# Wavelet mixing, causal attention and expert-choice mixture-of-experts feed-forward over image tokens

A Trainium2 kernel in raw Bass, and a series of changes to it. Each change is traced through the code, then its result is given.

The first phase takes 32 images through a software pipeline in which the `emit` of each engine but sync handles several images at different stages. A search on the vector and tensor engines then selects 1028 tokens for each of eight experts. The second phase runs each expert job as three chunks: gpsimd gathers rows into `yg`, the tensor engine multiplies with high and low weight parts, the scalar engine applies the activation and the gate, and gpsimd scatters rows into `out_rows` by accumulation. `place` computes the gather indices of coming jobs in between, through PSUM. Counting semaphores, awaited at absolute values, order all engines and buffers.

## The inputs

The reference program's inputs, by name, type and shape:

~~~text
x: float32 [32, 256, 256, 1]
cls_tok: float32 [1, 1, 256]
L0_tok_Wa: float32 [1024, 1]
L0_tok_ba: float32 [1]
L0_tok_Wd1: float32 [3072, 3]
L0_tok_bd1: float32 [3]
L0_tok_Wd2: float32 [12288, 3]
L0_tok_bd2: float32 [3]
L0_tok_Wd3: float32 [49152, 3]
L0_tok_bd3: float32 [3]
L0_attn_R: float32 [256, 256]
L0_ffn_gate_w: float32 [8, 256]
L0_ffn_ln_gamma: float32 [256]
L0_ffn_ln_beta: float32 [256]
L0_ffn_fc1s: float32 [8, 1024, 256]
L0_ffn_b1s: float32 [8, 1024]
L0_ffn_fc2s: float32 [8, 256, 1024]
L0_ffn_b2s: float32 [8, 256]
~~~

## The kernel

This version passes the check below. Parts that the changes do not touch are left out, as marked.

~~~python
from contextlib import ExitStack
import concourse.bass as bass
from concourse import mybir
ALU = mybir.AluOpType
ACT = mybir.ActivationFunctionType
AX_X = mybir.AxisListType.X
F32 = mybir.dt.float32
F32R = mybir.dt.float32r
BF16 = mybir.dt.bfloat16
F16 = mybir.dt.float16
I32 = mybir.dt.int32
P = 128
NB = 32
NH = 2
D = 256
NT = 257
NE = 8
NF = 1024
KTOK = NB * NT // NE
NJ = 10
CG = 8
DG = D + NE
LEAF = 4
SLOTS = [P] * 8 + [KTOK - 8 * P]
CHUNKS = [(0, 3), (3, 6), (6, 9)]
TAIL_W = sum(SLOTS[6:])
EPS = 1e-5
MASKED = -1.0e9
PARTS = ((0, 0), (0, 1), (1, 0))
TESTS = 13
BITS = 26
CONST = {}
# ... lines 33 to 38 left out
NCONST = _at
def build_program(nc, x, cls_tok, Wa, ba, Wd1, bd1, Wd2, bd2, Wd3, bd3, R, gate_w, gate_wT, gamma, beta,
                  fc1T, b1, fc2T, b2, b2T, const, out, debug=None):
    ctx = ExitStack()
    with ctx:
        def sb(name, shape, dt=F32):
            return ctx.enter_context(nc.sbuf_tensor(name, shape, dt))
        def sem(name):
            return ctx.enter_context(nc.semaphore(name))
        rows = nc.dram_tensor("rows", [NB * NT, DG], F32).ap()
        out_rows = out.rearrange("b t d -> (b t) d")
        bank = [ctx.enter_context(nc.psum_tensor(f"bank{i}", [P, 512], F32)) for i in range(8)]
# ... lines 51 to 53 left out
        RB = [{1: [bank[3 * h + k][:, 0:384] for k in range(3)], 3: [bank[3 * h + k][:, 384:480] for k in range(3)],
               2: [bank[6][:, 0:192], bank[6][:, 192:384], bank[7][:, 0:192]]} for h in range(NH)]
        RA = [bank[3 * h][:, 480:512] for h in range(NH)]
        C = sb("C", [P, NCONST])
        def cst(name):
            return C[:, CONST[name][0]:CONST[name][1]]
# ... lines 60 to 70 left out
        GL = sb("GL", [P, NB, NH, NE])
        GM = sb("GM", [P, NB, NH, NE])
        sd0 = sb("sd0", [P, NB, NH])
        dm = sb("dm", [P, NB, NH])
        GV = sb("GV", [P, NH, 2, 4, NB])
        V = sb("V", [P, 2, NT])
# ... lines 77 to 95 left out
        TB = sb("TB", [P, 2, NT + 3], BF16)
# ... lines 97 to 99 left out
        SM = sb("SM", [P, 9, 3])
# ... lines 101 to 115 left out
        def sb(name, shape, dt=F32):
            return phase.enter_context(nc.sbuf_tensor(name, shape, dt))
        BIG = sb("BIG", [P, NB * NH * D])
        XS = BIG[:, :].rearrange("p (h g b c) -> p h g b c", h=NH, b=NB, c=CG)
        ARENA = sb("ARENA", [P, 10816])
        a = [0]
        def cut(n):
            a[0] += n
            assert a[0] <= 10816, a[0]
            return ARENA[:, a[0] - n:a[0]]
        WP = cut(NH * D * NJ).rearrange("p (h c j) -> p h c j", h=NH, c=D)
# ... lines 127 to 136 left out
        Q = [cut(NH * D).rearrange("p (h c) -> p h c", h=NH) for _ in range(2)]
        Ex = [cut(NH * DG).rearrange("p (h c) -> p h c", h=NH) for _ in range(4)]
        ERT = [cut(2 * D).rearrange("p (c t) -> p c t", c=2) for _ in range(2)]
        PTS = [cut(384) for _ in range(2)]
        U = [cut(NH * DG).rearrange("p (h c) -> p h c", h=NH) for _ in range(2)]
# ... lines 142 to 147 left out
        ET = [sb(f"ET{i}", [P, 2, NT]) for i in range(2)]
# ... lines 149 to 151 left out
        ST = [sb(f"ST{i}", [P, 16]) for i in range(2)]
# ... lines 153 to 158 left out
        TUG = sb("TUG", [P, NB, NH, NE])
        TEG = sb("TEG", [P, NB, NH, NE])
        TST = sb("TST", [P, NB + 4, 16])
        LM = sb("LM", [CG * NJ, NB, CG])
# ... lines 163 to 168 left out
        CX = sb("CX", [P, DG])
# ... lines 170 to 176 left out
        WH = [[ctx.enter_context(nc.sbuf_tensor(f"w{l}{'hl'[i]}{eh}", [P, k, n], F32R)) for i in range(2)]
              for l, k, n in ((1, 2, NF), (2, 8, D)) for eh in range(2)]
        w1s, w2s = WH[0:2], WH[2:4]
        hT = [[ctx.enter_context(nc.sbuf_tensor(f"h{'hl'[i]}{p}", [P, 8, 384], F32R)) for i in range(2)]
              for p in range(2)]
        yT = [None, None]
        yT[0] = ctx.enter_context(nc.sbuf_tensor("yh", [P, 2, 384], F32R))
        raw = ctx.enter_context(nc.sbuf_tensor("raw", [P, 2 * NF], F32))
        yT[1] = ctx.enter_context(nc.sbuf_tensor("yl", [P, 2, 384], F32R))
        yr = ctx.enter_context(nc.sbuf_tensor("yr", [P, 2, 384], F32))
        oT = ctx.enter_context(nc.sbuf_tensor("oT", [P, 2, TAIL_W], F32))
        hr = [ctx.enter_context(nc.sbuf_tensor(f"hr{i}", [P, 384], F32)) for i in range(2)]
        ob = [ctx.enter_context(nc.sbuf_tensor(f"ob{i}", [P, D], F32)) for i in range(3)]
        yg = [ctx.enter_context(nc.sbuf_tensor(f"yg{i}", [P, 9, DG], F32)) for i in range(2)]
# ... lines 191 to 197 left out
        def after(eng, name, count):
            if not isinstance(count, int) or count > 0:
                eng.wait_ge(s[name], count)
        def apart(eng):
            eng.nop(nofuse=True)
        LAG = 4
        UNROLL = 4
        class Step:
            def __init__(self, i, k):
                self.n, self.p, self.r = i * UNROLL + k, k % 2, k % 4
                self.h = i * (UNROLL // 2) + k // 2
        HEAD, TAIL = 4, 28
        def steps(eng, emit):
            def images(i, k, bounded):
                return [Step(i, k)] + [Step(i, k + d) if not bounded or 0 <= k + d < NB else None
                                       for d in range(1, -LAG - 1, -1)]
            for k in range(HEAD):
                emit(*images(0, k, True))
            with eng.Fori(HEAD // UNROLL, TAIL // UNROLL) as i:
                for k in range(UNROLL):
                    emit(*images(i, k, False))
            for k in range(TAIL, NB + LAG):
                emit(*images(0, k, True))
        class Job:
            def __init__(self, el, k):
                self.el, self.eh, self.c = el + k // 6, k // 3 % 2, k % 3
                self.q, self.j, self.p = self.el * 2 + self.eh, el * 6 + k, k % 2
                self.e = self.el + 4 * self.eh
                self.q_next = not (isinstance(self.q, int) and self.q == NE - 1)
                self.t0, self.t1 = CHUNKS[self.c]
                self.w = sum(SLOTS[self.t0:self.t1])
        def early(prev, tiles):
            return tiles[:max(0, len(tiles) - 3)] if prev else tiles
        def spread(tiles, at, steps_):
            return [tile for i, tile in enumerate(tiles) if (i + 1) * steps_ // (len(tiles) + 1) == at]
        def back_bank(t):
            return bank[4 + t % 2][:, 0:D] if t < 8 else bank[4][:, D:2 * D]
        def behind(cur):
            if cur and cur.c == 1 and not (isinstance(cur.q, int) and cur.q == 0):
                return Job(cur.el, cur.eh * 3 - 1)
        def jobs(eng, emit):
            def one(el, k):
                if isinstance(el, int) and el == 0 and k < 3:
                    tiles = [[(3, t) for t in range(9)], [(6, t) for t in range(5)], [(6, t) for t in range(5, 9)]][k]
                else:
                    far = k // 3 * 3 + 6
                    tiles = [(far, t) for t in range(*((0, 2), (2, 5), (5, 9))[k % 3])]
                last = isinstance(el, int) and el == 3
                emit(Job(el, k - 1) if k or not isinstance(el, int) or el else None, Job(el, k),
                     Job(el, k + 1) if not last or k < 5 else None,
                     [(Job(el, f), t) for f, t in tiles if not last])
            for k in range(6):
                one(0, k)
            with eng.Fori(1, 3) as el:
                for k in range(6):
                    one(el, k)
            for k in range(6):
                one(3, k)
            emit(Job(3, 5), None, None, [])
        block = ctx.enter_context(nc.Block())
        @block.sync
        def _(sp):
# ... lines 260 to 287 left out
            def emit(_t, _nxt, _a, _b, _c, _d, m):
                if m:
                    dst = out_img[bass.ds(m.n, 1), D:].rearrange("b (h p d) -> p (b h) d", h=NH, p=P)
                    sp.wait_ge(s["base"], m.n + 1)
                    sp.dma_start(dst, Bs[m.p][:, :, :]).then_inc(s[f"base_st{m.p}"], 16)
                    dst = rows_img[bass.ds(m.n, 1), DG:].rearrange("b (h p d) -> p (b h) d", h=NH, p=P)[:, :, 0:D]
                    sp.wait_ge(s["yp"], m.n + 1)
                    sp.dma_start(dst, Yp[m.p][:, :, :]).then_inc(s[f"yp_st{m.p}"], 16)
            steps(sp, emit)
            def weights(el, eh, layer):
                q, e = el * 2 + eh, el + 4 * eh
                after(sp, "wlo", q * 2 + layer)
# ... lines 300 to 321 left out
            for r in range(3):
                sp.wait_ge(s[f"scat{r}"], 16 * 3 * NE)
        @block.gpsimd
        def _(po):
# ... lines 326 to 334 left out
            def columns(m):
# ... lines 336 to 347 left out
                g.tensor_tensor(dst[:, :, 32:64], L2[:, :, 0::2], L2[:, :, 1::2], ALU.subtract).then_inc(s["xc"], 1)
            def emit(t, nxt, _a, b, _c, _d, m):
                if b:
                    after(po, "hcE", b.n - 1)
                po.wait_ge(s["var"], t.n + 1)
                g.tensor_tensor(ST[t.p][:, 8:14], A6[:, :], mhalf[:, :], ALU.pow).then_inc(s["pow"], 1)
                if nxt:
                    columns(nxt)
                po.wait_ge(s["pow"], t.n + 1)
                g.tensor_copy(TST[:, bass.ds(t.n, 1), :].rearrange("p b k -> p (b k)"), ST[t.p][:, :])\
                    .then_inc(s["tab"], 1)
# ... lines 359 to 362 left out
            def low(eh, q, layer):
                hi, lo = (w1s, w2s)[layer][eh]
                po.wait_ge(s["whi"], q * 2 + layer + 1)
                g.tensor_tensor(lo[:, :, :].rearrange("p a b -> p (a b)"), raw[:, :],
                                hi[:, :, :].rearrange("p a b -> p (a b)"), ALU.subtract).then_inc(s["wlo"], 1)
# ... lines 368 to 370 left out
            def gather(job):
                eh = job.eh
                for t, m in enumerate(SLOTS):
                    po.wait_ge(s["ixd"], job.q * 9 + t + 1)
                    apart(po)
                    g.indirect_dma_start(out=yg[eh][0:m, t, :], out_offset=None, in_=rows,
                                         in_offset=tok(ap=idx[eh][0:m, t:t + 1], axis=0))\
                        .then_inc(s[f"gat{eh}{t // 3}"], 16)
                if not isinstance(job.q, int) or job.q > 1:
                    for r in range(3):
                        po.wait_ge(s[f"scat{r}"], (job.q - 1) * 48)
                apart(po)
                g.tensor_copy(sidx[eh][:, 0:8], idx[eh][:, 0:8])
                g.tensor_copy(sidx[eh][0:SLOTS[8], 8:9], idx[eh][0:SLOTS[8], 8:9]).then_inc(s["idc"], 1)
            def scatter(job):
                for t in range(job.t0, job.t1):
                    m = SLOTS[t]
                    po.wait_ge(s["omul"], job.q * 9 + t + 1)
                    if t == 0:
                        po.wait_ge(s["idc"], job.q + 1)
                        for r in range(3):
                            after(po, f"scat{r}", job.q * 48)
                    apart(po)
                    g.indirect_dma_start(out=out_rows, out_offset=tok(ap=sidx[job.eh][0:m, t:t + 1], axis=0),
                                         in_=ob[t % 3][0:m, :], in_offset=None, compute_op=ALU.add)\
                        .then_inc(s[f"scat{t % 3}"], 16)
            po.wait_ge(s["cls_st"], 48)
            for q in range(2):
                po.wait_ge(s[f"base_st{q}"], 16 * NB // 2)
                po.wait_ge(s[f"yp_st{q}"], 16 * NB // 2)
            po.wait_ge(s["vt_st"], 32)
            gather(Job(0, 0))
            def emit(prev, cur, nxt, _tiles):
                if behind(cur):
                    scatter(behind(cur))
                if prev and (prev.c < 2 or not cur):
                    scatter(prev)
                if cur and cur.q_next and cur.c != 1:
                    low(1 - cur.eh, cur.q + 1, cur.c // 2)
                if cur and cur.c == 1 and cur.q_next:
                    gather(Job(cur.el, cur.eh * 3 + 3))
            jobs(po, emit)
        @block.scalar
        def _(act):
            act.dma_start(bandb[:, 0:1], ba.unsqueeze(0).partition_broadcast(NB).rearrange("p a b -> p (a b)"))\
                .then_inc(s["ld_bias"], 16)
# ... lines 417 to 419 left out
            A = nc.scalar
# ... lines 421 to 429 left out
            A.activation(z2[:, 1:NJ], z2[:, 1:NJ], ACT.Exp)
            A.activation(z2[:, 0:1], zz[:, 0:1], ACT.Exp, scale=-1.0).then_inc(s["z_e"], 1)
            def emit(t, _nxt, _a, b, c, d, m):
                if d:
                    after(act, "pt", d.n - 1)
                    after(act, "u", d.n - 1)
                    after(act, "rv", d.n - 1)
                    act.wait_ge(s["nmax"], d.n + 1)
                    A.activation(Pr[d.p][:, 0:129], Sb[:, 0:129], ACT.Exp, bias=nmx[d.p][:, 0:1],
                                 accum_out=rsm[d.p][:, 0:1])
                    A.activation(Pr[d.p][:, 129:386], Sb[:, 129:386], ACT.Exp, bias=nmx[d.p][:, 1:2],
                                 accum_out=rsm[d.p][:, 1:2]).then_inc(s["pexp"], 1)
                if c:
                    after(act, "sm", c.n - 1)
                    act.wait_ge(s["et"], c.n + 1)
                    A.activation(ET[c.p][:, :, 1:NT], Tb[:, :].rearrange("p (c t) -> p c t", c=2), ACT.Copy)\
                        .then_inc(s["et_ev"], 1)
                if d:
                    after(act, "av", d.n - 1)
                    act.wait_ge(s["pt"], d.n + 1)
                    A.activation(PTS[d.p][:, :], Pb[:, 0:384], ACT.Copy).then_inc(s["pt_ev"], 1)
                if b:
                    after(act, "h1", b.n - 3)
                    act.wait_ge(s["st0_b"], b.n + 1)
                    A.activation(hc[b.r][:, :, :], Hb[:, :].rearrange("p (h c) -> p h c", h=NH), ACT.Copy)
                if c:
                    act.wait_ge(s["er"], c.n + 1)
                    A.activation(ERT[c.p][:, :, :], Rb[:, :].rearrange("p (c t) -> p c t", c=2), ACT.Copy)\
                        .then_inc(s["er_ev"], 1)
                if b:
                    after(act, "av", b.n - 3)
                    act.wait_ge(s["nrm"], t.n + 1)
                    for h in range(NH):
                        last = A.activation(Ex[b.r][:, h, 0:D], Hb[:, h * D:(h + 1) * D], ACT.Identity,
                                            bias=N6[t.p][:, h:h + 1], scale=ST[t.p][:, 8 + h:9 + h])
                    last.then_inc(s["hcE"], 1)
                if m:
                    after(act, f"yp_st{m.p}", m.h * 16)
                    act.wait_ge(s["nrm"], t.n + 1)
                    for h in range(NH):
                        last = A.activation(Yp[m.p][:, h, :], H1[m.p][:, h, :], ACT.Identity,
                                            bias=N6[t.p][:, 4 + h:5 + h], scale=ST[t.p][:, 12 + h:13 + h])
                    last.then_inc(s["yp"], 1)
                    after(act, f"base_st{m.p}", m.h * 16)
                    for h in range(NH):
                        last = A.activation(Bs[m.p][:, h, :], H1[m.p][:, h, :], ACT.Identity,
                                            bias=N6[t.p][:, 2 + h:3 + h], scale=O1[t.p][:, h:h + 1])
                    last.then_inc(s["base"], 1)
            steps(act, emit)
            def high(eh, q, layer):
                hi = (w1s, w2s)[layer][eh][0]
                act.wait_ge(s["wld"], (q * 2 + layer + 1) * 16)
                A.activation(hi[:, :, :].rearrange("p a b -> p (a b)"), raw[:, :], ACT.Copy).then_inc(s["whi"], 1)
            def high_rows(job):
                act.wait_ge(s["yr"], job.j + 1)
                after(act, "hmm", job.j * 8)
                A.activation(yT[0][:, :, 0:job.w], yr[:, :, 0:job.w], ACT.Copy).then_inc(s["yhi"], 1)
            act.wait_ge(s["gt_c"], 6)
            A.activation(GM[:, :, :, :], GL[:, :, :, :], ACT.Tanh).then_inc(s["gt_t"], 1)
            def gated(job):
                for t in range(job.t0, job.t1):
                    m = SLOTS[t]
                    if job.c < 2:
                        act.wait_ge(s["oadd"], job.q * 6 + t + 1)
                        src = ot[t % 2][0:m, :]
                    else:
                        act.wait_ge(s["obk"], job.q + 1)
                        src = back_bank(t)[0:m, :]
                    after(act, f"scat{t % 3}", (job.q * 3 + t // 3) * 16)
                    apart(act)
                    A.activation(ob[t % 3][0:m, :], src, ACT.Copy,
                                 scale=yg[job.eh][0:m, t, bass.ds(job.e + D, 1)]).then_inc(s["omul"], 1)
            def emit(prev, cur, nxt, _tiles):
                if cur:
                    for f in range(8):
                        n = cur.j * 8 + f + 1
                        after(act, "hlo", n - 2)
                        act.wait_ge(s["hmm"], n)
                        apart(act)
                        A.activation(hr[f % 2][:, 0:cur.w], Lb[f % 3][:, 0:cur.w], ACT.Gelu_apprx_tanh,
                                     bias=b1s[:, bass.ds(cur.e, 1), f]).then_inc(s["hact"], 1)
                        act.wait_ge(s["hact"], n)
                        A.activation(hT[cur.p][0][:, f, 0:cur.w], hr[f % 2][:, 0:cur.w], ACT.Copy)\
                            .then_inc(s["hhi"], 1)
                        if f == 2 and behind(cur):
                            gated(behind(cur))
                if nxt:
                    high_rows(nxt)
                if cur and cur.q_next and cur.c != 1:
                    high(1 - cur.eh, cur.q + 1, cur.c // 2)
                if prev and (prev.c < 2 or not cur):
                    gated(prev)
            act.wait_ge(s["xc"], NB)
            high(0, 0, 0)
            high(0, 0, 1)
            act.wait_ge(s["ld_par"], 96)
            high_rows(Job(0, 0))
            jobs(act, emit)
        @block.tensor
        def _(pe):
            T = nc.tensor
            pe.wait_ge(s["ld_const"], 16)
            def repeat(lv, h, out_, k):
                r = D >> lv + 1
                if lv == 3:
                    w, src = cst("rep3")[0:32, h * P:(h + 1) * P], slice(0, 32)
                else:
                    w, src = cst(f"rep{lv}")[h * r:(h + 1) * r, :], slice(h * r, (h + 1) * r)
                return T.matmul(out_, w, (bandA[src, :] if k is None else band[lv][src, k, :]), start=True, stop=True)
# ... lines 539 to 565 left out
            for c in range(2):
                last = T.transpose(Tb[:, c * P:(c + 1) * P], CX[:, c * P:(c + 1) * P], ident)
            last.then_inc(s["et0"], 1)
            pe.wait_ge(s["lg_r"], 1)
            T.matmul(Hb[0:NB, 0:NJ], lgr[:, :], cst("pick")[0:CG * NJ, :], start=True, stop=True).then_inc(s["z_mm"], 1)
            pe.wait_ge(s["bw_t"], 1)
            T.transpose(Hb[0:NJ, 32:32 + NB], bw[:, :], ident[0:NB, 0:NB]).then_inc(s["z_mm"], 1)
            pe.wait_ge(s["bw_c"], 1)
            for q in range(LEAF):
                last = T.matmul(Hb[:, 128 + q * NB:128 + (q + 1) * NB], cst("spread")[0:NJ, q * P:(q + 1) * P],
                                bwT[:, :], start=True, stop=True)
            last.then_inc(s["w8_mm"], 1)
            pe.wait_ge(s["cvt"], 1)
            pe.wait_ge(s["ld_par"], 96)
            pe.wait_ge(s["w8"], 1)
            def emit(_t, _nxt, a, b, c, d, _m):
                if b:
                    after(pe, "hcE", b.n)
                    pe.wait_ge(s["q"], b.n + 1)
                    T.matmul(Hb[:, :], cst("inv"), Q[b.p].rearrange("p h c -> p (h c)"), start=True, stop=True)\
                        .then_inc(s["h0"], 1)
                if c:
                    after(pe, "et_ev", c.n)
                    pe.wait_ge(s["hcE"], c.n + 1)
                    for j in range(2):
                        for h in range(NH):
                            last = T.transpose(Tb[:, j * D + h * P:j * D + (h + 1) * P],
                                               Ex[c.r][:, h, j * P:(j + 1) * P], ident)
                    last.then_inc(s["et"], 1)
                if a:
                    after(pe, "zw", a.n * 2)
                    pe.wait_ge(s["xc"], a.n + 1)
                    T.matmul(Zb[:, :], cst("fwd"), Xc[a.p].rearrange("p h c -> p (h c)"), start=True, stop=True)\
                        .then_inc(s["z_done"], 1)
                if d:
                    after(pe, "pt_ev", d.n)
                    pe.wait_ge(s["eg_ev"], d.n + 1)
                    pe.wait_ge(s["pexp"], d.n + 1)
                    for q, c0 in enumerate((1, 130, 258)):
                        last = T.transpose(Pb[:, q * P:(q + 1) * P], Pr[d.p][:, c0:c0 + P], ident)
                    last.then_inc(s["pt"], 1)
                if c:
                    after(pe, "er_ev", c.n)
                    pe.wait_ge(s["et_ev"], c.n + 1)
                    for e in range(2):
                        for j in range(2):
                            last = T.matmul(Rb[:, e * D:(e + 1) * D], Rw[:, j, e * P:(e + 1) * P],
                                            ET[c.p][:, j, 1:NT], start=(j == 0), stop=(j == 1))
                    last.then_inc(s["er"], 1)
                if d:
                    after(pe, "u", d.n)
                    pe.wait_ge(s["pt_ev"], d.n + 1)
                    T.matmul(Ab[0][:, 0:DG], PTS[d.p][:, 0:P], Ex[d.r][:, 0, :], start=True, stop=True)
                    T.matmul(Ab[1][:, 0:DG], PTS[d.p][:, P:2 * P], Ex[d.r][:, 0, :], start=True, stop=False)
                    T.matmul(Ab[1][:, 0:DG], PTS[d.p][:, 2 * P:3 * P], Ex[d.r][:, 1, :], start=False, stop=True)\
                        .then_inc(s["av"], 1)
                if c:
                    for h in range(NH):
                        for j in range(2):
                            last = T.matmul(Pb[:, 400 + h * NE:400 + (h + 1) * NE],
                                            ET[c.p][:, j, 1 + h * P:1 + (h + 1) * P], gwT[:, j, :],
                                            start=(j == 0), stop=(j == 1))
                    last.then_inc(s["eg"], 1)
                    after(pe, "pexp", c.n)
                    pe.wait_ge(s["er_ev"], c.n + 1)
                    for h, (c0, w) in enumerate(((0, 129), (129, 257))):
                        for j in range(2):
                            T.matmul(Sb[:, c0:c0 + w], ERT[c.p][:, j, h * P:(h + 1) * P], ET[c.p][:, j, 0:w],
                                     start=(j == 0), stop=False)
                        last = T.matmul(Sb[:, c0 + w - P:c0 + w], identb[:, :], causalb[:, :], start=False, stop=True)
                    last.then_inc(s["sm"], 1)
# ... lines 637 to 644 left out
            with pe.Fori(0, BITS // TESTS) as i:
                for u in range(TESTS):
                    pe.wait_ge(s["cn"], i * TESTS + u + 1)
                    T.matmul(bank[1][:, 0:2], sameh[:, :], cnt[:, :], start=True, stop=True).then_inc(s["thr"], 1)
            pe.wait_ge(s["tk_c"], 1)
            T.matmul(bank[2][:, 0:2], cst("same"), cgt[:, :], start=True, stop=True)
            T.matmul(bank[3][:, 0:2], cst("before"), tot[:, :], start=True, stop=True).then_inc(s["tk_mm"], 1)
            pe.wait_ge(s["tk_c"], 2)
            T.matmul(bank[4][:, 0:2], cst("before"), tot[:, :], start=True, stop=True).then_inc(s["tk_mm"], 1)
            def place(job, t):
                n, m = job.q * 9 + t, SLOTS[t]
                if t == 0:
                    pe.wait_ge(s["ohd"], job.q + 1)
                after(pe, "smc", n)
                T.matmul(bank[7][0:m, 0:NT + 3], oh[:, t * P:t * P + m], TB[:, job.eh, :], start=True,
                         stop=True).then_inc(s["smm"], 1)
            def turn(job):
                after(pe, "yt", job.j)
                pe.wait_ge(s[f"gat{job.eh}{job.c}"], 48 * (job.el + 1))
                for d in range(2):
                    for t in range(job.t0, job.t1):
                        m, at = SLOTS[t], (t - job.t0) * P
                        last = T.transpose(bank[2 + d][:, at:at + m], yg[job.eh][0:m, t, d * P:(d + 1) * P],
                                           ident[0:m, 0:m])
                last.then_inc(s["yt_t"], 1)
            def back(job):
                pe.wait_ge(s["oev"], job.q * 2 + 2)
                for d in range(2):
                    for t in range(job.t0, job.t1):
                        m, at = SLOTS[t], (t - job.t0) * P
                        last = T.transpose(back_bank(t)[0:m, d * P:(d + 1) * P], oT[:, d, at:at + m], ident)
                last.then_inc(s["obk"], 1)
            def emit(prev, cur, nxt, tiles):
                if cur:
                    if cur.c == 0:
                        pe.wait_ge(s["wlo"], cur.q * 2 + 1)
                    pe.wait_ge(s["yt"], cur.j + 1)
                    for f in range(8):
                        after(pe, "hact", cur.j * 8 + max(0, f - 2))
                        for n, (d, i, k) in enumerate((d, i, k) for d in range(2) for i, k in PARTS):
                            last = T.matmul(Lb[f % 3][:, 0:cur.w], w1s[cur.eh][i][:, d, f * P:(f + 1) * P],
                                            yT[k][:, d, 0:cur.w], start=(n == 0), stop=(n == 5))
                        last.then_inc(s["hmm"], 1)
                        if f == 0 and behind(cur):
                            back(behind(cur))
                        for tile in spread(early(prev, tiles), f, 8):
                            place(*tile)
                if nxt:
                    turn(nxt)
                if prev:
                    if prev.c == 0:
                        pe.wait_ge(s["wlo"], prev.q * 2 + 2)
                    pe.wait_ge(s["hlo"], (prev.j + 1) * 8)
                    for t in range(prev.t0, prev.t1) if prev.c < 2 else ():
                        at = (t - prev.t0) * P
                        after(pe, "oadd", prev.q * 6 + t - 1)
                        if t < 2:
                            after(pe, "omul", prev.q * 9)
                        for n, (f, i, k) in enumerate((f, i, k) for f in range(8) for i, k in PARTS):
                            last = T.matmul(bank[4 + t % 2][:, 0:D], hT[prev.p][i][:, f, at:at + P],
                                            w2s[prev.eh][k][:, f, :], start=(n == 0), stop=(n == 23))
                        last.then_inc(s["om"], 1)
                        for tile in spread(tiles[-3:], t - prev.t0, 3):
                            place(*tile)
                    if prev.c == 2:
                        for d in range(2):
                            after(pe, "oadd", prev.q * 6 + 5 + d)
                            for n, (f, i, k) in enumerate((f, i, k) for f in range(8) for i, k in PARTS):
                                last = T.matmul(bank[4 + d][:, 0:TAIL_W], w2s[prev.eh][i][:, f, d * P:(d + 1) * P],
                                                hT[prev.p][k][:, f, 0:TAIL_W], start=(n == 0), stop=(n == 23))
                            last.then_inc(s["omt"], 1)
                            for tile in spread(tiles, d, 2):
                                place(*tile)
                        if not cur:
                            back(prev)
            pe.wait_ge(s["tc"], 1)
            for t in range(9):
                place(Job(0, 0), t)
                if t == 5:
                    turn(Job(0, 0))
            jobs(pe, emit)
        @block.vector
        def _(dve):
            v = nc.vector
            dve.wait_ge(s["ld_const"], 16)
            v.tensor_copy(identb[:, :], ident)
            v.tensor_copy(sameh[:, :], cst("same"))
            v.tensor_copy(causalb[:, :], cst("causal")).then_inc(s["cvt"], 1)
# ... lines 733 to 758 left out
            k = [0]
            def link(ins):
                k[0] += 1
                ins.then_inc(s["cls_t2"], 1)
                dve.wait_ge(s["cls_t2"], k[0])
# ... lines 764 to 801 left out
            dve.wait_ge(s["lg_mm"], 1)
            v.tensor_tensor(LM[:, :, :], Zb[0:CG * NJ, 0:NB * CG].rearrange("p (b c) -> p b c", c=CG),
                            cst("diag")[0:CG * NJ, :].unsqueeze(1).to_broadcast([CG * NJ, NB, CG]), ALU.mult)\
                .then_inc(s["lg_m"], 1)
            dve.wait_ge(s["lg_m"], 1)
            v.tensor_reduce(lgr[:, :], LM[:, :, :], AX_X, ALU.add).then_inc(s["lg_r"], 1)
            dve.wait_ge(s["z_mm"], 1)
            dve.wait_ge(s["ld_bias"], 64)
            v.tensor_tensor(zz[:, :], Hb[0:NB, 0:NJ], bandb[:, :], ALU.add).then_inc(s["z_c"], 1)
            dve.wait_ge(s["z_c"], 1)
            v.tensor_reduce(mx3[:, :], zz[:, 1:NJ].rearrange("p (l j) -> p l j", j=3), AX_X, ALU.max)\
                .then_inc(s["z_c"], 1)
            dve.wait_ge(s["z_c"], 2)
# ... lines 815 to 817 left out
            v.tensor_reduce(mx3[:, :], z2[:, 1:NJ].rearrange("p (l j) -> p l j", j=3), AX_X, ALU.add)
            link(v.tensor_scalar(bw[:, 0:1], z2[:, 0:1], 1.0, None, ALU.add))
            v.reciprocal(mx3[:, :], mx3[:, :])
            link(v.reciprocal(bw[:, 0:1], bw[:, 0:1]))
            v.tensor_tensor(bw[:, 1:NJ].rearrange("p (l j) -> p l j", j=3), z2[:, 1:NJ].rearrange("p (l j) -> p l j", j=3),
                            mx3[:, :].unsqueeze(2).to_broadcast([NB, 3, 3]), ALU.mult).then_inc(s["bw_t"], 1)
            dve.wait_ge(s["z_mm"], 2)
            v.tensor_copy(bwT[:, :], Hb[0:NJ, 32:32 + NB]).then_inc(s["bw_c"], 1)
            dve.wait_ge(s["w8_mm"], 1)
            for q, (c0, c1) in enumerate(((0, 1), (1, 2), (2, 4), (4, 8))):
                last = v.tensor_copy(W8[:, :, c0:c1],
                                     Hb[:, 128 + q * NB:128 + (q + 1) * NB].unsqueeze(2).to_broadcast([P, NB, c1 - c0]))
            last.then_inc(s["w8"], 1)
            dve.wait_ge(s["w8"], 1)
            dve.wait_ge(s["et0"], 1)
            for q in range(2):
                last = v.tensor_copy(ET[q][:, :, 0], Tb[:, 0:D].rearrange("p (c t) -> p c t", c=2)[:, :, 0])
            link(last)
            for q in range(2):
                link(v.memset(ST[q][:, :], 1.0))
            def emit(t, _nxt, a, b, c, d, m):
                st = ST[t.p]
                after(dve, "tab", t.n - 1)
                if b:
                    dve.wait_ge(s["h0"], b.n + 1)
                    for h in range(NH):
                        last = v.bn_stats(bn0[:, h, :], Hb[:, h * D:(h + 1) * D])
                    last.then_inc(s["st0_b"], 1)
                if d:
                    dve.wait_ge(s["eg_ev"], d.n + 1)
                    v.tensor_copy(TEG[:, bass.ds(d.n, 1), :, :].rearrange("p b h e -> p (b h) e"), Ex[d.r][:, :, D:DG])\
                        .then_inc(s["teg"], 1)
                if b:
# ... lines 851 to 855 left out
                if d:
                    dve.wait_ge(s["pexp"], d.n + 1)
                    after(dve, "tab", t.n)
                    v.reciprocal(ST[1 - t.p][:, 14:16], rsm[d.p][:, :]).then_inc(s["rv"], 1)
                if b:
                    dve.wait_ge(s["st0"], b.n + 1)
# ... lines 862 to 939 left out
            def col(a, b, step=1, late=LAG):
                return TST[:, late:late + NB, a:b:step]
            def wide(ap):
                return ap.unsqueeze(3).to_broadcast(sh)
# ... lines 944 to 1013 left out
            link(last)
            v.tensor_copy(tot[:, :], sc[:, :, NT - 1]).then_inc(s["tk_c"], 1)
            v.tensor_tensor(TB[:, :, 0:NT], sc[:, :, :], ge[:, :, :], ALU.subtract)
            v.tensor_copy(TB[:, :, NT:NT + 1], cst("batch").unsqueeze(1).to_broadcast([P, 2, 1]))
# ... lines 1018 to 1029 left out
            s["row"] = sem("row_chain")
            def one_hot(job):
                after(dve, "smm", job.q * 9)
                v.tensor_scalar(ohu[:, :], iot[:, :], begM[:, bass.ds(job.el, 1), job.eh], None, ALU.is_ge)\
                    .then_inc(s["ohu"], 1)
                dve.wait_ge(s["ohu"], job.q + 1)
                v.scalar_tensor_tensor(out=oh[:, :], in0=iot[:, :], scalar=finM[:, bass.ds(job.el, 1), job.eh],
                                       in1=ohu[:, :], op0=ALU.is_lt, op1=ALU.mult).then_inc(s["ohd"], 1)
            def place(job, t):
                m, n = SLOTS[t], job.q * 9 + t
                if t == 0:
                    if not isinstance(job.q, int) or job.q > 1:
                        for c in range(3):
                            dve.wait_ge(s[f"gat{job.eh}{c}"], 48 * job.el)
                        dve.wait_ge(s["idc"], job.q - 1)
                r0 = n * 3
                B = bank[7]
                dve.wait_ge(s["smm"], n + 1)
                v.tensor_copy(SM[0:m, t, :], B[0:m, NT:NT + 3]).then_inc(s["row"], 1)
                dve.wait_ge(s["row"], r0 + 1)
                v.scalar_tensor_tensor(out=rk[0:m, t:t + 1], in0=cst("slot")[0:m, t:t + 1], scalar=SM[0:m, t, 1:2],
                                       in1=SM[0:m, t, 2:3], op0=ALU.subtract, op1=ALU.subtract)\
                    .then_inc(s["row"], 1)
                dve.wait_ge(s["row"], r0 + 2)
                v.tensor_scalar(jk[0:m, :], B[0:m, 0:NT], rk[0:m, t:t + 1], None, ALU.is_le, ALU.add,
                                accum_out=pos[0:m, t:t + 1]).then_inc(s["smc"], 1)
                v.tensor_scalar(rowf[0:m, t:t + 1], SM[0:m, t, 0:1], float(NT), -1.0, ALU.mult, ALU.add)\
                    .then_inc(s["row"], 1)
                dve.wait_ge(s["smc"], n + 1)
                dve.wait_ge(s["row"], r0 + 3)
                v.tensor_tensor(idx[job.eh][0:m, t:t + 1], rowf[0:m, t:t + 1], pos[0:m, t:t + 1], ALU.add)\
                    .then_inc(s["ixd"], 1)
            def scaled(job):
                dve.wait_ge(s["yt_t"], job.j + 1)
                for d in range(2):
                    last = v.tensor_scalar(yr[:, d, 0:job.w], bank[2 + d][:, 0:job.w], gam[:, d:d + 1],
                                           bet[:, d:d + 1], ALU.mult, ALU.add)
                last.then_inc(s["yr"], 1)
            def low_rows(job):
                dve.wait_ge(s["yhi"], job.j + 1)
                v.tensor_tensor(yT[1][:, :, 0:job.w], yr[:, :, 0:job.w], yT[0][:, :, 0:job.w], ALU.subtract)\
                    .then_inc(s["yt"], 1)
            def emit(prev, cur, nxt, tiles):
                if cur:
                    for f in range(8):
                        n = cur.j * 8 + f + 1
                        dve.wait_ge(s["hhi"], n)
                        v.tensor_tensor(hT[cur.p][1][:, f, 0:cur.w], hr[f % 2][:, 0:cur.w],
                                        hT[cur.p][0][:, f, 0:cur.w], ALU.subtract).then_inc(s["hlo"], 1)
                        for tile in spread(early(prev, tiles), f, 8):
                            place(*tile)
                if nxt:
                    scaled(nxt)
                    if not prev:
                        low_rows(nxt)
                if prev:
                    if prev.c == 0:
                        dve.wait_ge(s[f"bld{prev.eh}"], (prev.el + 1) * 16)
                    for t in range(prev.t0, prev.t1) if prev.c < 2 else ():
                        m = SLOTS[t]
                        dve.wait_ge(s["om"], prev.q * 6 + t + 1)
                        if t < 2:
                            after(dve, "omul", prev.q * 9)
                        else:
                            dve.wait_ge(s["omul"], prev.q * 9 + t - 1)
                        v.tensor_tensor(ot[t % 2][0:m, :], bank[4 + t % 2][0:m, 0:D], b2b[prev.eh][0:m, :], ALU.add)\
                            .then_inc(s["oadd"], 1)
                        for tile in spread(tiles[-3:], t - prev.t0, 3):
                            place(*tile)
                        if nxt and t == prev.t0:
                            low_rows(nxt)
                    if prev.c == 2:
                        for d in range(2):
                            dve.wait_ge(s["omt"], prev.q * 2 + d + 1)
                            if d == 0:
                                after(dve, "obk", prev.q)
                            apart(dve)
                            v.tensor_scalar(oT[:, d, :], bank[4 + d][:, 0:TAIL_W], b2c[:, bass.ds(prev.e, 1), d], None,
                                            ALU.add).then_inc(s["oev"], 1)
                            if nxt and d == 1:
                                low_rows(nxt)
                            for tile in spread(tiles, d, 2):
                                place(*tile)
                if tiles and tiles[-1][1] == 8 and tiles[-1][0].q_next:
                    one_hot(Job(tiles[-1][0].el, tiles[-1][0].eh * 3 + 3))
            dve.wait_ge(s["ld_par"], 96)
            dve.wait_ge(s["zero"], 2)
            one_hot(Job(0, 0))
            for t in range(9):
                place(Job(0, 0), t)
                if t == 5:
                    scaled(Job(0, 0))
            low_rows(Job(0, 0))
            one_hot(Job(0, 3))
            jobs(dve, emit)
def constants():
    import numpy as np
    c = np.zeros((P, NCONST), np.float32)
    def put(name, a):
        c[:a.shape[0], CONST[name][0]:CONST[name][1]] = a
    put("ident", np.eye(P))
    haar, scale = np.zeros((P, P)), np.zeros(P)
    level = np.zeros(P, int)
    at = 0
    for lv, low in ((3, True), (3, False), (2, False), (1, False)):
        n = 1 << lv
        for y in range(P >> lv):
# ... lines 1137 to 1177 left out
def kernel(x, cls_tok, L0_tok_Wa, L0_tok_ba, L0_tok_Wd1, L0_tok_bd1, L0_tok_Wd2, L0_tok_bd2, L0_tok_Wd3, L0_tok_bd3,
# ... lines 1179 to 1182 left out
    def lay(a, *shape):
        return np.ascontiguousarray(a).reshape(shape)
# ... lines 1185 to 1205 left out
    args = [nc.dram_tensor(f"in_{k}", a.shape, mybir.dt.from_np(a.dtype), kind="ExternalInput").ap()
            for k, a in arrays.items()]
    out = nc.dram_tensor("out_0", (NB, NT, D), F32, kind="ExternalOutput").ap()
# ... lines 1209 to 1212 left out
~~~

## The check

Each version is built for the chip and then run in the instruction-level simulator with its race detector on. The run must end, and the outputs must be finite and agree with the reference within bounds. A version can fail by a data race (a PSUM bank conflict among them), a semaphore race, a deadlock, NaN or inf, wrong values, a read of memory that it has not written, or a refusal by the build. The simulator fills memory that was never written with NaN and refuses most reads of bytes that still belong to an earlier tile.

## Change 1, to the kernel above

~~~diff
--- before.py
+++ after.py
@@ -232,9 +232,6 @@
             return [tile for i, tile in enumerate(tiles) if (i + 1) * steps_ // (len(tiles) + 1) == at]
         def back_bank(t):
             return bank[4 + t % 2][:, 0:D] if t < 8 else bank[4][:, D:2 * D]
-        def behind(cur):
-            if cur and cur.c == 1 and not (isinstance(cur.q, int) and cur.q == 0):
-                return Job(cur.el, cur.eh * 3 - 1)
         def jobs(eng, emit):
             def one(el, k):
                 if isinstance(el, int) and el == 0 and k < 3:
@@ -401,13 +398,11 @@
             po.wait_ge(s["vt_st"], 32)
             gather(Job(0, 0))
             def emit(prev, cur, nxt, _tiles):
-                if behind(cur):
-                    scatter(behind(cur))
-                if prev and (prev.c < 2 or not cur):
+                if prev:
                     scatter(prev)
-                if cur and cur.q_next and cur.c != 1:
+                if nxt and cur.q_next and cur.c != 1:
                     low(1 - cur.eh, cur.q + 1, cur.c // 2)
-                if cur and cur.c == 1 and cur.q_next:
+                if cur and cur.c == 0 and cur.q_next:
                     gather(Job(cur.el, cur.eh * 3 + 3))
             jobs(po, emit)
         @block.scalar
@@ -486,19 +481,6 @@
                 A.activation(yT[0][:, :, 0:job.w], yr[:, :, 0:job.w], ACT.Copy).then_inc(s["yhi"], 1)
             act.wait_ge(s["gt_c"], 6)
             A.activation(GM[:, :, :, :], GL[:, :, :, :], ACT.Tanh).then_inc(s["gt_t"], 1)
-            def gated(job):
-                for t in range(job.t0, job.t1):
-                    m = SLOTS[t]
-                    if job.c < 2:
-                        act.wait_ge(s["oadd"], job.q * 6 + t + 1)
-                        src = ot[t % 2][0:m, :]
-                    else:
-                        act.wait_ge(s["obk"], job.q + 1)
-                        src = back_bank(t)[0:m, :]
-                    after(act, f"scat{t % 3}", (job.q * 3 + t // 3) * 16)
-                    apart(act)
-                    A.activation(ob[t % 3][0:m, :], src, ACT.Copy,
-                                 scale=yg[job.eh][0:m, t, bass.ds(job.e + D, 1)]).then_inc(s["omul"], 1)
             def emit(prev, cur, nxt, _tiles):
                 if cur:
                     for f in range(8):
@@ -511,14 +493,23 @@
                         act.wait_ge(s["hact"], n)
                         A.activation(hT[cur.p][0][:, f, 0:cur.w], hr[f % 2][:, 0:cur.w], ACT.Copy)\
                             .then_inc(s["hhi"], 1)
-                        if f == 2 and behind(cur):
-                            gated(behind(cur))
                 if nxt:
                     high_rows(nxt)
                 if cur and cur.q_next and cur.c != 1:
                     high(1 - cur.eh, cur.q + 1, cur.c // 2)
-                if prev and (prev.c < 2 or not cur):
-                    gated(prev)
+                if prev:
+                    for t in range(prev.t0, prev.t1):
+                        m = SLOTS[t]
+                        if prev.c < 2:
+                            act.wait_ge(s["oadd"], prev.q * 6 + t + 1)
+                            src = ot[t % 2][0:m, :]
+                        else:
+                            act.wait_ge(s["obk"], prev.q + 1)
+                            src = back_bank(t)[0:m, :]
+                        after(act, f"scat{t % 3}", (prev.q * 3 + t // 3) * 16)
+                        apart(act)
+                        A.activation(ob[t % 3][0:m, :], src, ACT.Copy,
+                                     scale=yg[prev.eh][0:m, t, bass.ds(prev.e + D, 1)]).then_inc(s["omul"], 1)
             act.wait_ge(s["xc"], NB)
             high(0, 0, 0)
             high(0, 0, 1)
@@ -667,13 +658,6 @@
                         last = T.transpose(bank[2 + d][:, at:at + m], yg[job.eh][0:m, t, d * P:(d + 1) * P],
                                            ident[0:m, 0:m])
                 last.then_inc(s["yt_t"], 1)
-            def back(job):
-                pe.wait_ge(s["oev"], job.q * 2 + 2)
-                for d in range(2):
-                    for t in range(job.t0, job.t1):
-                        m, at = SLOTS[t], (t - job.t0) * P
-                        last = T.transpose(back_bank(t)[0:m, d * P:(d + 1) * P], oT[:, d, at:at + m], ident)
-                last.then_inc(s["obk"], 1)
             def emit(prev, cur, nxt, tiles):
                 if cur:
                     if cur.c == 0:
@@ -681,12 +665,12 @@
                     pe.wait_ge(s["yt"], cur.j + 1)
                     for f in range(8):
                         after(pe, "hact", cur.j * 8 + max(0, f - 2))
+                        if f == 2 and isinstance(cur.j, int) and cur.j == 0:
+                            pe.wait_ge(s["smc"], 9)
                         for n, (d, i, k) in enumerate((d, i, k) for d in range(2) for i, k in PARTS):
                             last = T.matmul(Lb[f % 3][:, 0:cur.w], w1s[cur.eh][i][:, d, f * P:(f + 1) * P],
                                             yT[k][:, d, 0:cur.w], start=(n == 0), stop=(n == 5))
                         last.then_inc(s["hmm"], 1)
-                        if f == 0 and behind(cur):
-                            back(behind(cur))
                         for tile in spread(early(prev, tiles), f, 8):
                             place(*tile)
                 if nxt:
@@ -715,8 +699,12 @@
                             last.then_inc(s["omt"], 1)
                             for tile in spread(tiles, d, 2):
                                 place(*tile)
-                        if not cur:
-                            back(prev)
+                        pe.wait_ge(s["oev"], prev.q * 2 + 2)
+                        for d in range(2):
+                            for t in range(prev.t0, prev.t1):
+                                m, at = SLOTS[t], (t - prev.t0) * P
+                                last = T.transpose(back_bank(t)[0:m, d * P:(d + 1) * P], oT[:, d, at:at + m], ident)
+                        last.then_inc(s["obk"], 1)
             pe.wait_ge(s["tc"], 1)
             for t in range(9):
                 place(Job(0, 0), t)
@@ -805,6 +793,12 @@
                 .then_inc(s["lg_m"], 1)
             dve.wait_ge(s["lg_m"], 1)
             v.tensor_reduce(lgr[:, :], LM[:, :, :], AX_X, ALU.add).then_inc(s["lg_r"], 1)
+            dve.wait_ge(s["et0"], 1)
+            for q in range(2):
+                last = v.tensor_copy(ET[q][:, :, 0], Tb[:, 0:D].rearrange("p (c t) -> p c t", c=2)[:, :, 0])
+            link(last)
+            for q in range(2):
+                link(v.memset(ST[q][:, :], 1.0))
             dve.wait_ge(s["z_mm"], 1)
             dve.wait_ge(s["ld_bias"], 64)
             v.tensor_tensor(zz[:, :], Hb[0:NB, 0:NJ], bandb[:, :], ALU.add).then_inc(s["z_c"], 1)
~~~

The change transposes, gates and scatters the tail chunk without the one-step delay, gathers the next job at `cur.c == 0`, adds an `smc` wait, and adds an earlier initialisation of `ET` and `ST`. Two things are to be checked: whether all reads of the refilled `yg` and `sidx` precede the moved `gather`, and whether the undelayed `obk`, `omul` and `scat` waits can all be met.

`gather(Job(0, 6))` refills `yg[0]` and `sidx[0]`, and is now issued in the step whose `cur` is `Job(0, 3)`. In that step `scatter(prev)` stands in front of it and waits for `omul` 7, 8 and 9. Those increments come from the activations that read `yg[0]` as `scale`, and they follow `obk`, which the tensor engine raises after its `turn` reads. `sidx[0]` is rewritten only after every `scat` semaphore reaches 48, three scatters each. All reads come first, and later jobs add 9 and 48 to the same counts.

In that step the two `omt` increments let the vector engine raise `oev` to 2 before `low_rows`, so the transposes run and `obk` becomes 1. The scalar engine has issued `high_rows(nxt)` before its `obk` wait. Tile 6 needs `scat0` at 32, and tiles 0 and 3 were scattered in the two preceding scatter steps. `omul` reaches 9 and each `scat` 48.

`gather(Job(0, 3))` needs `ixd` 18, placed in the same step without it. The early initialisation needs from another engine only `et0`, raised before the tensor engine awaits `lg_r`. The added wait needs `smc` 9, raised before `jobs(dve)`. No wait points forward.

Verdict: it passes the check.

Result: the version passed the check.

## Change 2, to the kernel above

~~~diff
--- before.py
+++ after.py
@@ -401,8 +401,6 @@
             po.wait_ge(s["vt_st"], 32)
             gather(Job(0, 0))
             def emit(prev, cur, nxt, _tiles):
-                if behind(cur):
-                    scatter(behind(cur))
                 if prev and (prev.c < 2 or not cur):
                     scatter(prev)
                 if cur and cur.q_next and cur.c != 1:
~~~

The change removes the call to `scatter(behind(cur))` from the gpsimd engine's `emit` and leaves the other `scatter` call and its condition as they were. Two things are to be checked: whether the tail chunk of every job is scattered to `out_rows`, and whether the `scat` counts awaited by `gated`, `gather`, `scatter` and the sync engine are all reached.

The remaining call is guarded by `prev.c < 2 or not cur`. A tail chunk has `c` equal to 2, so it passes only in the closing `emit(Job(3, 5), None, None, [])`. The tails of jobs 0 to 6 are never scattered. Job 0 therefore adds only tiles 0 and 3 to `scat0`, tiles 1 and 4 to `scat1`, and tiles 2 and 5 to `scat2`: 32 each.

In the step with `cur` = `Job(0, 4)` the scalar engine still gates job 0's tail at `f == 2`. Tile 6 needs `scat0` at 32, which holds, and `omul` reaches 9. At the end of the step `gated(Job(0, 3))` takes tile 0 and waits for `scat0` at (1 * 3 + 0) * 16 = 48. It stays at 32. Gpsimd, in `scatter(Job(0, 3))`, waits for `omul` 10, which only that blocked activation raises. The tensor engine enters chunk 5 and stops at `f == 3` for `hact` 41, with 40 raised.

The missing output rows and the sync engine's wait for 384 are further faults, but the scalar engine blocks long before them. The kernel deadlocks.

Verdict: it deadlocks.

Result: the version deadlocked.

~~~text
DeadlockException: Deadlock detected!
simulate(): machine quiescent with 45 timeline(s) still parked — deadlock:
  core 0 I-1899: parked on SemWait { wait: SyncWait { sync_type: semaphore, id: 215, ant_name: Some("scat0"), wait_mode: sem_ge_imm, wait_value: Some(48), wait_reg: None }, receive_overhead_ns: 4 }
  core 0 I-4600: parked on DeviceAcquire { device: Engine { engine: PE, component: WAIT_STAGE }, role: OTHER, parts: DeviceParts { mask: 65535, mode: 0 } }
  core 0 I-4600: parked on SemWait { wait: SyncWait { sync_type: semaphore, id: 208, ant_name: Some("hact"), wait_mode: sem_ge_imm, wait_value: Some(41), wait_reg: None }, receive_overhead_ns: 29 }
  core 0 I-4601: parked on DeviceAcquire { device: Engine { engine: PE, component: WAIT_STAGE }, role: OTHER, parts: DeviceParts { mask: 65535, mode: 0 } }
[cut]
~~~

## Change 3, on top of change 1

~~~diff
--- before.py
+++ after.py
@@ -658,6 +658,13 @@
                         last = T.transpose(bank[2 + d][:, at:at + m], yg[job.eh][0:m, t, d * P:(d + 1) * P],
                                            ident[0:m, 0:m])
                 last.then_inc(s["yt_t"], 1)
+            def back(job):
+                pe.wait_ge(s["oev"], job.q * 2 + 2)
+                for d in range(2):
+                    for t in range(job.t0, job.t1):
+                        m, at = SLOTS[t], (t - job.t0) * P
+                        last = T.transpose(back_bank(t)[0:m, d * P:(d + 1) * P], oT[:, d, at:at + m], ident)
+                last.then_inc(s["obk"], 1)
             def emit(prev, cur, nxt, tiles):
                 if cur:
                     if cur.c == 0:
@@ -665,8 +672,6 @@
                     pe.wait_ge(s["yt"], cur.j + 1)
                     for f in range(8):
                         after(pe, "hact", cur.j * 8 + max(0, f - 2))
-                        if f == 2 and isinstance(cur.j, int) and cur.j == 0:
-                            pe.wait_ge(s["smc"], 9)
                         for n, (d, i, k) in enumerate((d, i, k) for d in range(2) for i, k in PARTS):
                             last = T.matmul(Lb[f % 3][:, 0:cur.w], w1s[cur.eh][i][:, d, f * P:(f + 1) * P],
                                             yT[k][:, d, 0:cur.w], start=(n == 0), stop=(n == 5))
@@ -793,12 +798,6 @@
                 .then_inc(s["lg_m"], 1)
             dve.wait_ge(s["lg_m"], 1)
             v.tensor_reduce(lgr[:, :], LM[:, :, :], AX_X, ALU.add).then_inc(s["lg_r"], 1)
-            dve.wait_ge(s["et0"], 1)
-            for q in range(2):
-                last = v.tensor_copy(ET[q][:, :, 0], Tb[:, 0:D].rearrange("p (c t) -> p c t", c=2)[:, :, 0])
-            link(last)
-            for q in range(2):
-                link(v.memset(ST[q][:, :], 1.0))
             dve.wait_ge(s["z_mm"], 1)
             dve.wait_ge(s["ld_bias"], 64)
             v.tensor_tensor(zz[:, :], Hb[0:NB, 0:NJ], bandb[:, :], ALU.add).then_inc(s["z_c"], 1)
~~~

The change adds a function `back` that nothing calls, removes the `smc` wait before job 0's `f == 2` matmuls, and removes the earlier of two initialisations of `ET` and `ST`. Two things are to be checked: whether job 0's placement results are read before anything overwrites their bank, and whether the remaining initialisation reads an intact `Tb` and precedes every reader of `ET` and `ST`.

Job 0's nine placements all use `bank[7]` on both engines. The vector engine calls `low_rows(Job(0, 0))` after all nine `place` calls, and the tensor engine waits for its `yt` increment before `f == 0`. Job 1's tile 0 is placed after `f == 0`, since 8 // 10 is 0, and `after(pe, "smc", n)` there waits for 9. Tile 1, after `f == 1`, waits for 10. The count of 9 is thus already met at `f == 2`, and the next writer of `bank[7]` asks for it itself.

The remaining initialisation waits for `et0`, then copies from `Tb`. The next writes to `Tb` are the transposes under `if c:`, behind `hcE` 1. The scalar engine raises that after `st0_b` 1, which the vector engine raises in its steps, past the initialisation. Column 0 of `ET` is read only by matmuls after those transposes.

The version it starts from already wrote `ST` a second time here, awaiting no reader in front of it. With the race detector on, every reader is ordered behind this write, and dropping the earlier one leaves that order intact. `back` is never called and emits nothing.

Verdict: it passes the check.

Result: the version passed the check.
